# Building the third batch of cross-tile one-hot matrices on the Vector engine instead of the Scalar engine

A Trainium2 kernel in raw Bass, reviewed for correctness before it was run.

## The reference

~~~python
import numpy as np
import jax
import jax.numpy as jnp
def _softmax(x, axis=-1):
    return jax.nn.softmax(x, axis=axis)
def _gelu(x):
    return jax.nn.gelu(x, approximate=True)
def _silu(x):
    return jax.nn.silu(x)
def _sigmoid(x):
    return jax.nn.sigmoid(x)
def _layernorm(x, axis=-1, eps=1e-05):
    m = jnp.mean(x, axis=axis, keepdims=True)
    v = jnp.var(x, axis=axis, keepdims=True)
    return (x - m) / jnp.sqrt(v + eps)
def _scatter_add(tgt, idx, src, axis=0):
    return tgt.at[idx].add(src)
def _segment_sum(src, seg, n):
    return jax.ops.segment_sum(src, seg, n)
kernel_name = 'mk_gps_d1_gnn_r16_01db31'
def setup_inputs(seed: int=0):
    np.random.seed(seed)
    _w = jnp.asarray
    def _rec_inputs():
        import jax
        import jax.numpy as jnp
        _gk = jax.random.key(seed)
        x = -0.0003713 + 1 * jax.random.normal(jax.random.fold_in(_gk, 1), (3125, 256), jnp.float32)
        _s = jax.random.randint(jax.random.fold_in(_gk, 2), (25000,), 0, 3125, jnp.int32)
        _d = jax.random.randint(jax.random.fold_in(_gk, 3), (25000,), 0, 3125, jnp.int32)
        _loop = jnp.arange(3125, dtype=jnp.int32)
        src = jnp.concatenate([_s, _d, _loop])
        dst = jnp.concatenate([_d, _s, _loop])
        _o = jnp.argsort(dst, stable=True)
        src = src[_o]
        dst = dst[_o]
        edge_weight = jax.random.uniform(jax.random.fold_in(_gk, 12), (53125,), jnp.float32, 0.0, 0.999999)
        return (x, src, dst, edge_weight)
    x, src, dst, edge_weight = _rec_inputs()
    def _L0_gnn_setup():
        import jax, jax.numpy as jnp
        import numpy as np
        N_NODES = 3125
        key = jax.random.key(seed)
        k1, k2, k3, k4, k5 = jax.random.split(key, 5)
        x = jax.random.normal(k1, (N_NODES, 256), dtype=jnp.float32)
        edge_row = jax.random.randint(k2, (50000,), 0, N_NODES, dtype=jnp.int32)
        edge_col = jax.random.randint(k3, (50000,), 0, N_NODES, dtype=jnp.int32)
        edge_val = jax.random.uniform(k4, (50000,), dtype=jnp.float32)
        W = jax.random.normal(k5, (256, 256), dtype=jnp.float32) * 0.0625
        b = jnp.zeros((256,), dtype=jnp.float32)
        return {'x': x, 'edge_row': edge_row, 'edge_col': edge_col, 'edge_val': edge_val, 'W': W, 'b': b}
    _L0_gnn_all = _L0_gnn_setup()
    _L0_gnn_in = {k: v for k, v in _L0_gnn_all.items() if k in ('W', 'b')}
    del _L0_gnn_all
    def _L0_mix_setup():
        import jax, jax.numpy as jnp
        import numpy as np
        NHEAD = 8
        ATT_EPS = 1e-06
        LN_EPS = 1e-05
        def _layernorm(x, g, b):
            mu = jnp.mean(x, axis=-1, keepdims=True)
            var = jnp.mean(jnp.square(x - mu), axis=-1, keepdims=True)
            return (x - mu) * jax.lax.rsqrt(var + LN_EPS) * g + b
        key = jax.random.key(seed)
        ks = jax.random.split(key, 7)
        N, L, C = (4, 1024, 256)
        s = 1.0 / np.sqrt(C)
        return {'x': jax.random.normal(ks[0], (N, L, C), jnp.float32), 'Wq': jax.random.normal(ks[1], (C, C), jnp.float32) * s, 'Wk': jax.random.normal(ks[2], (C, C), jnp.float32) * s, 'Wv': jax.random.normal(ks[3], (C, C), jnp.float32) * s, 'Wm': jax.random.normal(ks[4], (C, C), jnp.float32) * s, 'W1': jax.random.normal(ks[5], (2 * C, 2 * C), jnp.float32) * (1.0 / np.sqrt(2 * C)), 'W2': jax.random.normal(ks[6], (2 * C, C), jnp.float32) * (1.0 / np.sqrt(2 * C)), 'g1': jnp.ones((C,), jnp.float32), 'b1': jnp.zeros((C,), jnp.float32), 'g2': jnp.ones((C,), jnp.float32), 'b2': jnp.zeros((C,), jnp.float32)}
    _L0_mix_all = _L0_mix_setup()
    _L0_mix_in = {k: v for k, v in _L0_mix_all.items() if k in ('Wq', 'Wk', 'Wv', 'Wm', 'W1', 'W2', 'g1', 'b1', 'g2', 'b2')}
    del _L0_mix_all
    def _L0_ffn_setup():
        import jax, jax.numpy as jnp
        import numpy as np
        D_MODEL = 256
        N_EXPERTS = 16
        HIDDEN = 512
        SCALE = 0.02
        key = jax.random.key(seed)
        ks = jax.random.split(key, 5)
        x = jax.random.normal(ks[0], (4, 512, D_MODEL), dtype=jnp.float32)
        gate_w = jax.random.normal(ks[1], (D_MODEL, N_EXPERTS), dtype=jnp.float32) * SCALE
        gate_b = jnp.zeros((N_EXPERTS,), dtype=jnp.float32)
        w1 = jax.random.normal(ks[2], (N_EXPERTS, D_MODEL, HIDDEN), dtype=jnp.float32) * SCALE
        w2 = jax.random.normal(ks[3], (N_EXPERTS, D_MODEL, HIDDEN), dtype=jnp.float32) * SCALE
        w3 = jax.random.normal(ks[4], (N_EXPERTS, HIDDEN, D_MODEL), dtype=jnp.float32) * SCALE
        return {'x': x, 'gate_w': gate_w, 'gate_b': gate_b, 'w1': w1, 'w2': w2, 'w3': w3}
    _L0_ffn_all = _L0_ffn_setup()
    _L0_ffn_in = {k: v for k, v in _L0_ffn_all.items() if k in ('gate_w', 'gate_b', 'w1', 'w2', 'w3')}
    del _L0_ffn_all
    return {'x': x, 'src': src, 'dst': dst, 'edge_weight': edge_weight, 'L0_gnn_W': _L0_gnn_in['W'], 'L0_gnn_b': _L0_gnn_in['b'], 'L0_mix_Wq': _L0_mix_in['Wq'], 'L0_mix_Wk': _L0_mix_in['Wk'], 'L0_mix_Wv': _L0_mix_in['Wv'], 'L0_mix_Wm': _L0_mix_in['Wm'], 'L0_mix_W1': _L0_mix_in['W1'], 'L0_mix_W2': _L0_mix_in['W2'], 'L0_mix_g1': _L0_mix_in['g1'], 'L0_mix_b1': _L0_mix_in['b1'], 'L0_mix_g2': _L0_mix_in['g2'], 'L0_mix_b2': _L0_mix_in['b2'], 'L0_ffn_gate_w': _L0_ffn_in['gate_w'], 'L0_ffn_gate_b': _L0_ffn_in['gate_b'], 'L0_ffn_w1': _L0_ffn_in['w1'], 'L0_ffn_w2': _L0_ffn_in['w2'], 'L0_ffn_w3': _L0_ffn_in['w3']}
def reference(x, src, dst, edge_weight, L0_gnn_W, L0_gnn_b, L0_mix_Wq, L0_mix_Wk, L0_mix_Wv, L0_mix_Wm, L0_mix_W1, L0_mix_W2, L0_mix_g1, L0_mix_b1, L0_mix_g2, L0_mix_b2, L0_ffn_gate_w, L0_ffn_gate_b, L0_ffn_w1, L0_ffn_w2, L0_ffn_w3):
    import jax
    import jax.numpy as jnp
    def _L0_gnn_ref(x, edge_row, edge_col, edge_val, W, b):
        import jax, jax.numpy as jnp
        import numpy as np
        N_NODES = 3125
        msgs = edge_val[:, None] * x[edge_col]
        agg = jax.ops.segment_sum(msgs, edge_row, num_segments=N_NODES)
        return jnp.einsum('nf,of->no', agg, W) + b
    def _L0_mix_ref(x, Wq, Wk, Wv, Wm, W1, W2, g1, b1, g2, b2):
        import jax, jax.numpy as jnp
        import numpy as np
        NHEAD = 8
        ATT_EPS = 1e-06
        LN_EPS = 1e-05
        def _layernorm(x, g, b):
            mu = jnp.mean(x, axis=-1, keepdims=True)
            var = jnp.mean(jnp.square(x - mu), axis=-1, keepdims=True)
            return (x - mu) * jax.lax.rsqrt(var + LN_EPS) * g + b
        N, L, C = x.shape
        H = NHEAD
        D = C // H
        q = (x @ Wq).reshape(N, L, H, D)
        k = (x @ Wk).reshape(N, L, H, D)
        v = (x @ Wv).reshape(N, L, H, D)
        Q = jax.nn.elu(q) + 1.0
        K = jax.nn.elu(k) + 1.0
        v = v / L
        KV = jnp.einsum('nshd,nshv->nhdv', K, v)
        Z = 1.0 / (jnp.einsum('nlhd,nhd->nlh', Q, K.sum(axis=1)) + ATT_EPS)
        msg = jnp.einsum('nlhd,nhdv,nlh->nlhv', Q, KV, Z) * L
        msg = msg.reshape(N, L, C) @ Wm
        msg = _layernorm(msg, g1, b1)
        h = jnp.concatenate([x, msg], axis=-1) @ W1
        h = jax.nn.relu(h) @ W2
        msg = _layernorm(h, g2, b2)
        return x + msg
    def _L0_ffn_ref(x, gate_w, gate_b, w1, w2, w3):
        import jax, jax.numpy as jnp
        import numpy as np
        D_MODEL = 256
        N_EXPERTS = 16
        HIDDEN = 512
        SCALE = 0.02
        n_experts = w1.shape[0]
        logits = jnp.einsum('bsd,de->bse', x, gate_w) + gate_b
        probs = jax.nn.softmax(logits, axis=-1)
        top_probs, top_idx = jax.lax.top_k(probs, 2)
        top_probs = top_probs / jnp.sum(top_probs, axis=-1, keepdims=True)
        dispatch = jnp.sum(jax.nn.one_hot(top_idx, n_experts, dtype=x.dtype) * top_probs[..., None], axis=-2)
        h1 = jnp.einsum('bsd,edh->bseh', x, w1)
        h2 = jnp.einsum('bsd,edh->bseh', x, w2)
        hidden = jax.nn.silu(h1) * h2
        expert_out = jnp.einsum('bseh,eho->bseo', hidden, w3)
        return jnp.einsum('bseo,bse->bso', expert_out, dispatch)
    xn = _layernorm(x, axis=-1)
    x = x + _L0_gnn_ref(xn, src, dst, edge_weight, L0_gnn_W, L0_gnn_b) + _L0_mix_ref(xn[None], L0_mix_Wq, L0_mix_Wk, L0_mix_Wv, L0_mix_Wm, L0_mix_W1, L0_mix_W2, L0_mix_g1, L0_mix_b1, L0_mix_g2, L0_mix_b2)[0]
    x = x + _L0_ffn_ref(_layernorm(x, axis=-1)[None], L0_ffn_gate_w, L0_ffn_gate_b, L0_ffn_w1, L0_ffn_w2, L0_ffn_w3)[0]
    return x
_drawn_inputs = setup_inputs
def setup_inputs(seed=0):
    import zlib
    import numpy as np
    out = dict(_drawn_inputs(seed))
    spreads = {'L0_gnn_b': (0.0, 0.1),
     'L0_mix_g1': (1.0, 0.2),
     'L0_mix_b1': (0.0, 0.382),
     'L0_mix_g2': (1.0, 0.2),
     'L0_mix_b2': (0.0, 0.1),
     'L0_ffn_gate_b': (0.0, 0.8)}
    factors = {'L0_ffn_gate_w': 8.0, 'L0_ffn_w1': 8.0, 'L0_ffn_w2': 8.0, 'L0_ffn_w3': 8.0}
    for name, (base, spread) in spreads.items():
        noise = np.random.default_rng([zlib.crc32(name.encode()), seed]).standard_normal(out[name].shape)
        drawn = base * np.exp(spread * noise) if base else spread * noise
        out[name] = jnp.asarray(drawn.astype(out[name].dtype))
    for name, factor in factors.items():
        out[name] = (out[name] * factor).astype(out[name].dtype)
    return out
~~~

## The kernel before

This version passed the check below.

Parts that the change does not touch are left out, as marked.

~~~python
import math
from contextlib import ExitStack
import concourse.bass as bass
from concourse import mybir
ALU = mybir.AluOpType
ACT = mybir.ActivationFunctionType
F32 = mybir.dt.float32
BF16 = mybir.dt.bfloat16
I32 = mybir.dt.int32
AX = mybir.AxisListType.X
DVE = (mybir.EngineType.DVE,)
PE = (mybir.EngineType.PE,)
SP = (mybir.EngineType.SP,)
P = 128
U = 5
LN_EPS = 1e-5
ATT_EPS = 1e-6
HEADS = 8
def gps_layer(nc, x, src, dst, edge_weight, gnn_W, gnn_b, Wq, Wk, Wv, Wm, W1, W2, g1, b1, g2, b2,
              gate_w, gate_b, ew1, ew2, ew3, out):
    N, C = x.shape
    KC = C // P
    NT = -(-N // P)
    LAST = N - (NT - 1) * P
    TURNS = NT // U
    E = src.shape[0]
    NG = 13
    COLS = -(-E // P)
    GE = COLS // NG
    GT = GE
    LAST_ROW = E - (P - 1) * COLS
    BINS = NT
    CROSS = BINS - 1
    STEPS = GT + CROSS
    FIELDS = 7
    LOW = 64
    CH = 8
    CHUNKS = GE // CH
    GC = 4
    EVEN = P - 16
    ROUND = LAST // 16 * 16
    YS = 4
    BATCH = 8
    HOTS = 2 * BATCH
    LEAD = 6
    PAIRS = CROSS // 2
    EVICTS = GT + PAIRS
    RING = 4
    UNITS = GT // 2 + PAIRS
    HID = W1.shape[1]
    HC = HID // P
    NE = gate_w.shape[1]
    EH = ew1.shape[2]
    EHC = EH // P
    ETILES = (2 * N + NE * (P - 1)) // P
    HD = C // HEADS
    HPC = P // HD
    WS = 4
# ... lines 59 to 61 left out
    y_rows = nc.dram_tensor("y_rows", [N, C], F32).ap()
    n3_rows = nc.dram_tensor("n3_rows", [N, C], F32).ap()
    chosen_rows = nc.dram_tensor("chosen_rows", [(2 * NT + ETILES) * P, C], F32).ap()
    with ExitStack() as ctx:
        def sb(name, shape, dt=F32):
            return ctx.enter_context(nc.sbuf_tensor(name, shape, dt))
        def sem(name):
            return ctx.enter_context(nc.semaphore(name))
# ... lines 70 to 74 left out
        ident = sb("ident", [P, P])
        iota = sb("iota", [P, P])
        bin_base = sb("bin_base", [P, CROSS])
        before = sb("before", [P, P])
        after = sb("after", [P, P])
# ... lines 80 to 94 left out
        XK = sb("XK", [P, KC, C])
        keys_sum = sb("keys_sum", [P, C])
        KV = sb("KV", [P, KC, P + 1])
# ... lines 98 to 112 left out
        relu_h = sb("relu_h", [P, HC, 2 * P])
        first_use = sb("first_use", [P, CROSS * P])
        assert 5 * COLS <= CROSS * P
        edge_i = first_use[:, 0:2 * COLS].bitcast(I32).rearrange("p (a c) -> p a c", a=2)
        edge_part = first_use[:, 2 * COLS:4 * COLS].bitcast(I32).rearrange("p (a c) -> p a c", a=2)
        weight_in = first_use[:, 4 * COLS:5 * COLS]
        cross_hots = first_use[:, 0:CROSS * P].rearrange("p (b c) -> p b c", c=P)
        pieces = sb("pieces", [P, COLS // 2, FIELDS, 2], BF16)
        piece = [pieces[:, :, f, :] for f in range(FIELDS)]
# ... lines 122 to 127 left out
        def late(*shape, dt=F32):
            n = math.prod(shape)
            a = count[:, l_at[0]:l_at[0] + n]
            l_at[0] += n
            names = "abcd"[0:len(shape)]
            a = a if dt == F32 else a.bitcast(dt)
            return a if len(shape) == 1 else a.rearrange(f"p ({' '.join(names)}) -> p {' '.join(names)}", **dict(zip(names, shape)))
        logits, gates, slots, slot_parts = late(NT, NE), late(2, NT), late(2, NT, dt=I32), late(2, 2, NT, dt=I32)
        token_tile, token_of = late(ETILES), late(ETILES, dt=I32)
        assert l_at[0] <= 1 + BINS * GE
        in_tile = sb("in_tile", [P, CH // 2, GT, 2], BF16)
        record = [sb(f"record{k}", [P, CH // 2, FIELDS, GT, 2], BF16) for k in range(2)]
        in_slot = [sb(f"in_slot{k}", [P, CH, P], BF16) for k in range(2)]
        place_b = sb("place_b", [P, GE], BF16)
        place_i = sb("place_i", [P, 3, GE], I32)
        place_f = sb("place_f", [P, GE])
        ends = sb("ends", [BINS, 1])
        tile_start = sb("tile_start", [BINS, GT])
        meets = sb("meets", [BINS, GT])
        start_i = sb("start_i", [GT, 4, CROSS], I32)
        tile_no = sb("tile_no", [GT, 1])
        listT = sb("listT", [GT, P])
        met_first = sb("met_first", [GT, CROSS])
        picked = [sb(f"picked{h}", [P, CROSS]) for h in range(2)]
        bin_of = [sb(f"bin_of{h}", [1, GT], I32) for h in range(2)]
        cross_row = [sb(f"cross_row{h}", [1, CROSS], I32) for h in range(2)]
        parts = sb("parts", [P, 3, GT])
        gather_i = [sb(f"gather_i{h}", [P, GT], I32) for h in range(2)]
        listed = [sb(f"listed{h}", [P, 2, GT]) for h in range(2)]
        node, weight = [a[:, 0, :] for a in listed], [a[:, 1, :] for a in listed]
        node_in_bin = [sb(f"node_in_bin{h}", [P, GT]) for h in range(2)]
        hot = sb("hot", [P, HOTS, P])
        at = [0]
        def ring(width, slots_=U, start=None):
            if start is not None:
                at[0] = start
            a = arena[:, at[0]:at[0] + slots_ * width].rearrange("p (s c) -> p s c", c=width)
            at[0] += slots_ * width
            return a
        y_ring = w1[:, :, :].rearrange("p k n -> p (k n)").rearrange("p (s c) -> p s c", c=C)
        keys_of, k_neg = w2[:, :, :], wm[:, :, :]
        assert at[0] <= 2 * GT * C
        n3 = ring(C, NT, NT * C)
        n3T = ring(C, 4)
        assert at[0] <= 2 * GT * C
        e_xT = ring(C, 2, 0)
        e_act = ring(EH, 2)
# ... lines 175 to 182 left out
        e_x = e_space[:, slot_size:slot_size + WS * C].rearrange("p (s c) -> p s c", c=C)
        assert e_end + NT * P <= 2 * GT * C
        in_place = arena[:, e_end:e_end + NT * P].bitcast(BF16).rearrange("p (a t s) -> p a t s", a=2, s=P)
        in_etile = e_space[:, 0:NT * ETILES].bitcast(BF16).rearrange("p (a t n) -> p a t n", a=2, n=ETILES)
# ... lines 187 to 194 left out
        def routing(*shape, dt=F32):
# ... lines 196 to 200 left out
            if len(shape) == 2:
                a = a.rearrange("p (a b) -> p a b", b=shape[1])
            return a if dt == F32 else a.bitcast(dt)
        psum = ctx.enter_context(nc.psum_tensor("psum", [P, 8 * 512], F32))
        bank = [psum[:, i * 512:(i + 1) * 512] for i in range(8)]
        cross_before, ends_col, ends_row, bins_of_tiles, in_order = (
            bank[7][:, 0:BINS], bank[7][0:BINS, 32:33], bank[7][0:GT, 40:40 + BINS], bank[7][:, 72:72 + GT],
            bank[7][:, 104:104 + FIELDS * GT])
        turned_list, picked_list = bank[7][0:GT, 352:352 + P], bank[7][:, 480:480 + CROSS]
        edges_padded, edges_loaded, weights_loaded, first_weights, zero_pad = sem("edges_padded"), sem("edges_loaded"), sem("weights_loaded"), sem("first_weights"), sem("zero_pad")
        gnn_loaded, late_weights = sem("gnn_loaded"), sem("late_weights")
        consts_ready, var_ready, std_ready, xn_ready, y_stored = sem("consts_ready"), sem("var_ready"), sem("std_ready"), sem("xn_ready"), [sem(f"y_stored{h}") for h in range(2)]
        x_loaded = [sem(f"x_loaded{i}") for i in range(TURNS)]
        gnn_turned, gnnT_ready = sem("gnn_turned"), sem("gnnT_ready")
        xn_turned, xnT_kept, y_made, y_kept, k_made, k_exp, k_ready = (
            sem("xn_turned"), sem("xnT_kept"), sem("y_made"), sem("y_kept"), sem("k_made"), sem("k_exp"), sem("k_ready"))
        xk_added, keys_summed, xk_ready, kv_made, kvd_ready = sem("xk_added"), sem("keys_summed"), sem("xk_ready"), sem("kv_made"), sem("kvd_ready")
        base_ready, biases_loaded = sem("base_ready"), sem("biases_loaded")
        counts_ready, prefix_ready, record_ready, reordered, list_ready = sem("counts_ready"), sem("prefix_ready"), sem("record_ready"), sem("reordered"), sem("list_ready")
        hot_ready, met, evicted, rows_named = sem("hot_ready"), sem("met"), sem("evicted"), sem("rows_named")
        scaled = sem("scaled")
        cross_hot_ready, d_root = sem("cross_hot_ready"), sem("d_root")
        list_kept, list_turned, listT_kept, list_picked, picks_kept = (
            sem("list_kept"), sem("list_turned"), sem("listT_kept"), sem("list_picked"), sem("picks_kept"))
        gathered = [[sem(f"gathered{h}_{q}") for q in range(GT // GC)] for h in range(2)]
        places_ready, slot_hot_ready = sem("places_ready"), sem("slot_hot_ready")
        d_q, d_exp, d_elu, d_att, d_msg = sem("d_q"), sem("d_exp"), sem("d_elu"), sem("d_att"), sem("d_msg")
        d_msgT, d_msgT_kept, d_merged, d_n1 = sem("d_msgT"), sem("d_msgT_kept"), sem("d_merged"), sem("d_n1")
        d_n1T, d_n1T_kept, d_hidden, d_relu, d_down, d_down_read = (
            sem("d_n1T"), sem("d_n1T_kept"), sem("d_hidden"), sem("d_relu"), sem("d_down"), sem("d_down_read"))
        d_var, d_std = [sem(f"d_var{n}") for n in range(2)], [sem(f"d_std{n}") for n in range(2)]
        n3_ready, n3_stored, n3_turned, n3T_kept, gated = sem("n3_ready"), sem("n3_stored"), sem("n3_turned"), sem("n3T_kept"), sem("gated")
        logits_neg, exp_ready, choice_counts, choice_prefix, slots_ready = sem("logits_neg"), sem("exp_ready"), sem("choice_counts"), sem("choice_prefix"), sem("slots_ready")
        etiles_made, row_numbers, tile_numbers = sem("etiles_made"), sem("row_numbers"), sem("tile_numbers")
        places_made, tokens_summed, tokens_ready = sem("places_made"), sem("tokens_summed"), sem("tokens_ready")
        e_weights = [sem(f"e_weights{s}") for s in range(WS)]
        e_rows = [sem(f"e_rows{s}") for s in range(WS)]
        e_turned, e_feat, e_h1, e_h2, e_silu, e_hidden, e_out, e_out_sb = (
            sem("e_turned"), sem("e_feat"), sem("e_h1"), sem("e_h2"), sem("e_silu"), sem("e_hidden"), sem("e_out"), sem("e_out_sb"))
        e_saved = [sem(f"e_saved{s}") for s in range(WS)]
        chosen_back, out_ready, out_written = [sem(f"chosen_back{i}") for i in range(TURNS)], sem("out_ready"), sem("out_written")
        def pair_of(i):
            return list(range(2 * i, min(2 * i + 2, NT)))
        def edges_of(a, g, k=None):
            first = g * GE + (0 if k is None else k * CH)
            return a[:, first:first + (GE if k is None else CH)]
        count_begin = count[:, 0:BINS * GE].rearrange("p (b c) -> p b c", c=GE)[:, :, 0]
        count_end = count[:, 1:1 + BINS * GE].rearrange("p (b c) -> p b c", c=GE)[:, :, GE - 1]
        x_tiles = x[0:(NT - 1) * P, :].rearrange("(t p) c -> p t c", p=P)
        def evictions(g, unit):
            return g * EVICTS + (2 * unit + 2 if unit < GT // 2 else GT + unit - GT // 2 + 1)
        def evictions_before(g, unit):
            return evictions(g, unit - RING) if unit >= RING else evictions(g - 1, unit - RING + UNITS)
        def bank_of(g, unit):
            return bank[(g * UNITS + unit) % RING]
        block = ctx.enter_context(nc.Block())
        @block.sync
        def _(sp):
            def load_x(i):
                if i < TURNS - 1:
                    sp.dma_start(agg[:, i * U:(i + 1) * U, :], x_tiles[:, i * U:(i + 1) * U, :]).then_inc(x_loaded[i], 16)
                else:
                    sp.dma_start(agg[:, NT - U:NT - 1, :], x_tiles[:, NT - U:NT - 1, :]).then_inc(x_loaded[i], 16)
                    sp.wait_ge(zero_pad, 1)
# ... lines 265 to 275 left out
            for a, b in ((bias_row[:, 0, :], b2), (bias_row[:, 1, :], gnn_b)):
                sp.dma_start(a, b.rearrange("(a c) -> a c", a=1).to_broadcast([P, C])).then_inc(biases_loaded, 16)
            for a, b in ((wky[:, :, 0:C], Wk), (wv[:, :, :], Wv)):
                sp.dma_start(a, b.rearrange(chunks, p=P)).then_inc(first_weights, 16)
            loads = [(wq[:, :, :], Wq.rearrange(chunks, p=P)), (gw[:, :, :], gate_w.rearrange(chunks, p=P)),
                     (g2r[:, :], g2.rearrange("(a c) -> a c", a=1).to_broadcast([P, C])),
                     (gate_row[:, :], gate_b.rearrange("(a c) -> a c", a=1).to_broadcast([P, NE]))]
            for a, b in loads:
                sp.dma_start(a, b).then_inc(weights_loaded, 16)
# ... lines 285 to 296 left out
            for i in range(TURNS):
                sp.wait_ge(n3_ready, (i + 1) * U)
                if i < TURNS - 1:
                    sp.dma_start(n3_tiles[:, i * U:(i + 1) * U, :], n3[:, i * U:(i + 1) * U, :]).then_inc(n3_stored, 16)
                else:
                    sp.dma_start(n3_tiles[:, i * U:NT - 1, :], n3[:, i * U:NT - 1, :]).then_inc(n3_stored, 16)
                    for first, end in ((0, ROUND), (ROUND, LAST)):
# ... lines 304 to 351 left out
        def _(act):
# ... lines 353 to 358 left out
            def slot_hot(g, k):
# ... lines 360 to 365 left out
                act.activation(in_slot[k % 2][:, :, :], in_slot[k % 2][:, :, :], ACT.Relu, scale=-1.0, bias=1.0).then_inc(slot_hot_ready, 1)
            def cross_hot(g, b):
                act.wait_ge(picks_kept, g + 1)
                if g >= 1:
                    act.wait_ge(met, (g - 1) * STEPS + GT + (b + 1) * BATCH)
                its = slice(b * BATCH, (b + 1) * BATCH)
                for j in range(BATCH):
                    act.activation(cross_hots[:, b * BATCH + j, :], iota[:, :], ACT.Abs, bias=picked[g % 2][:, b * BATCH + j:b * BATCH + j + 1])
                act.drain()
                act.activation(cross_hots[:, its, :], cross_hots[:, its, :], ACT.Relu, scale=-1.0, bias=1.0).then_inc(cross_hot_ready, 1)
            def first_scaled(i):
                act.wait_ge(d_root, i + 1)
                for j in range(len(pair_of(i))):
                    last = act.activation(tok[:, j, :], bank[5][:, j * C:(j + 1) * C], ACT.Identity,
# ... lines 380 to 470 left out
            for g in range(NG):
# ... lines 472 to 491 left out
                if g >= 1:
                    first_scaled(g)
                    n1_turned(g)
                cross_hot(g, 0)
                if more:
                    scale_rows(g + 1, 0)
                cross_hot(g, 1)
                hidden_relu(g, 0)
                if more:
                    scale_rows(g + 1, 1)
                    scale_rows(g + 1, 2)
                if sorts:
                    slot_hot(g + 2, 0)
                hidden_relu(g, 1)
                if more:
                    act.preload_act_table(ACT.Exp)
                    query_exp(g + 1)
                    act.preload_act_table(ACT.Sqrt)
                if sorts:
                    slot_hot(g + 2, 1)
                    slot_hot(g + 2, 2)
                std(1, g)
                cross_hot(g, 2)
                if sorts:
                    slot_hot(g + 2, 3)
                if more:
                    scale_rows(g + 1, 3)
                    scale_rows(g + 1, 4)
                    scale_rows(g + 1, 5)
                    message_turned(g + 1)
            def turned(t):
                act.wait_ge(n3_turned, t + 1)
                if t >= 4:
                    act.wait_ge(gated, t - 3)
                act.activation(n3T[:, t % 4, :], bank[t % 4][:, 0:C], ACT.Copy).then_inc(n3T_kept, 1)
            x_roots(TURNS)
            x_roots(TURNS + 1)
            for i in range(TURNS):
                if 1 <= i < TURNS - 1:
                    x_roots(TURNS + i + 1)
                for t in range(i * U, (i + 1) * U):
                    turned(t)
            act.preload_act_table(ACT.Exp)
            act.wait_ge(logits_neg, 1)
# ... lines 536 to 548 left out
        def _(pool):
# ... lines 550 to 569 left out
            pool.affine_select(out=valid[:, NT - 1:NT], in_=valid[:, NT - 1:NT], compare_op=ALU.is_gt, fill=0.0, base=LAST,
                               pattern=[[0, 1]], channel_multiplier=-1)
            pool.iota(iota[:, :], [[1, P]], base=0, channel_multiplier=0, allow_small_or_imprecise_dtypes=True)
            pool.iota(tile_no[:, :], [[0, 1]], base=0, channel_multiplier=1, allow_small_or_imprecise_dtypes=True)
            pool.drain()
            pool.iota(bin_base[:, :], [[P, CROSS]], base=P, channel_multiplier=0, allow_small_or_imprecise_dtypes=True)
            pool.iota(bin_no[:, :, :], [[1, BINS], [0, GE]], base=0, channel_multiplier=0, allow_small_or_imprecise_dtypes=True)
            pool.iota(tile_of[:, :, :], [[1, GT], [0, 2]], base=0, channel_multiplier=0, allow_small_or_imprecise_dtypes=True)
            pool.iota(tile_start[:, :], [[P, GT]], base=0, channel_multiplier=0, allow_small_or_imprecise_dtypes=True)
            pool.drain().then_inc(consts_ready, 1)
            pool.iota(token[:, :], [[0, NT]], base=0, channel_multiplier=1, allow_small_or_imprecise_dtypes=True)
            pool.iota(iota_b[:, :], [[1, P]], base=0, channel_multiplier=0, allow_small_or_imprecise_dtypes=True)
            for c in range(2):
                pool.iota(tile_twice[:, c, :, :], [[1, NT], [0, 2]], base=1 + c * NT, channel_multiplier=0, allow_small_or_imprecise_dtypes=True)
            pool.iota(spare_row[:, :], [[P, ETILES]], base=2 * NT * P, channel_multiplier=1, allow_small_or_imprecise_dtypes=True)
            pool.wait_ge(biases_loaded, 32)
            pool.tensor_tensor(bias_row[:, 0, :], bias_row[:, 0, :], bias_row[:, 1, :], ALU.add)
# ... lines 587 to 629 left out
        def _(pe):
# ... lines 631 to 763 left out
            def hidden(i, m):
# ... lines 765 to 767 left out
                for k in range(2 * KC):
                    operand = xnT[:, k, 2 * i * P:2 * i * P + w] if k < KC else feat[:, k - KC, 0:w]
                    last = pe.matmul(bank[5 + m // 2][:, m % 2 * w:(m % 2 + 1) * w], w1[:, k, m * P:(m + 1) * P], operand,
                                     start=(k == 0), stop=(k == 2 * KC - 1))
# ... lines 772 to 781 left out
            def beside(g, step):
                sorts, more = g + 2 < NG, g + 1 < NG
                if g == 0 and step == 3:
                    attend(0)
                if step == (9 if g == 0 else 1):
                    turn_tok(g, d_msg, d_msgT)
                if step == 4 and more:
                    turn_list(g + 1)
                if step == (12 if g == 0 else 5):
                    merge(g)
                if step == 13 and more:
                    pick_list(g + 1)
                if step == (19 if g == 0 else 15):
                    turn_tok(g, d_n1, d_n1T)
                if step == (21 if g == 0 else 19):
                    hidden(g, 0)
                if step == 20 and sorts:
                    prefix(g + 2)
                if step == (23 if g == 0 else 21):
                    hidden(g, 1)
                if step == 22:
# ... lines 803 to 820 left out
                    reorder(g + 2, 3)
            def add_up(g):
                h = g % 2
                pe.wait_ge(list_ready, g + 1)
                _, row_of = nc.values_load_multi_w_load_instructions(
                    cross_row[h][0:1, :], engines=PE, min_val=0, max_val=GT - 1,
                    skip_runtime_bounds_check_because="tiles are clipped when the list is made")
                pe.sem_inc(rows_named, 1)
                for t in range(GT):
                    if t % GC == 0:
                        pe.wait_ge(scaled, (g * GT + t) // GC + 1)
                    if t % BATCH == 0:
                        pe.wait_ge(hot_ready, (g * GT + t) // BATCH + 1)
                    if t % 2 == 0 and g * UNITS + t // 2 >= RING:
                        pe.wait_ge(evicted, evictions_before(g, t // 2))
                    pe.matmul(bank_of(g, t // 2)[:, (t % 2) * C:(t % 2 + 1) * C], hot[:, (g * GT + t) % HOTS, :], rows[h][:, t, :],
                              start=True, stop=True).then_inc(met, 1)
                    beside(g, t)
                for b in range(CROSS):
                    unit = GT // 2 + b // 2
                    if b % BATCH == 0:
                        pe.wait_ge(cross_hot_ready, (g * CROSS + b) // BATCH + 1)
                    if b % 2 == 0:
                        pe.wait_ge(evicted, evictions_before(g, unit))
                    pe.matmul(bank_of(g, unit)[:, (b % 2) * C:(b % 2 + 1) * C], cross_hots[:, b, :],
                              rows[h][:, bass.ds(row_of[b], 1), :].rearrange("p t c -> p (t c)"),
                              start=True, stop=True).then_inc(met, 1)
                    beside(g, GT + b)
            pe.wait_ge(weights_loaded, 16 * 8)
            query(0)
            for g in range(NG):
                add_up(g)
            def turn_n3(t):
                pe.wait_ge(n3_ready, t + 1)
                if t >= 4:
                    pe.wait_ge(n3T_kept, t - 3)
                for k in range(KC):
                    last = pe.transpose(bank[t % 4][:, k * P:(k + 1) * P], n3[:, t, k * P:(k + 1) * P], ident[:, :])
                last.then_inc(n3_turned, 1)
            def gate(t):
                pe.wait_ge(n3T_kept, t + 1)
                for k in range(KC):
                    last = pe.matmul(bank[7][:, t * NE:(t + 1) * NE], n3T[:, t % 4, k * P:(k + 1) * P], gw[:, k, :],
# ... lines 864 to 873 left out
            for c in range(2):
                for s in (places_made, row_numbers, tile_numbers):
                    pe.wait_ge(s, c + 1)
                for t in range(NT):
                    tokens = P if t < NT - 1 else LAST
                    last = pe.matmul(bank[6][:, 0:2 * ETILES], in_place[0:tokens, c, t, :],
                                     numbered[0:tokens, c, t, :, :].rearrange("p b n -> p (b n)"),
# ... lines 881 to 927 left out
        def _(dve):
# ... lines 929 to 931 left out
            def x_stats(i):
                if i < TURNS:
                    dve.wait_ge(x_loaded[i], 16 if i < TURNS - 1 else 32)
                i %= TURNS
                for t in range(i * U, (i + 1) * U):
# ... lines 937 to 960 left out
            def add_prefix(g):
                dve.wait_ge(prefix_ready, g + 1)
                dve.scalar_tensor_tensor(places, cross_before.unsqueeze(2).to_broadcast([P, BINS, GE]), -1.0, places,
                                         ALU.add, ALU.add)
                dve.tensor_copy(ends[:, :], ends_col)
# ... lines 966 to 986 left out
            def mark_tiles(g, k):
# ... lines 988 to 990 left out
                two = place_b[:, own].rearrange("p (a b) -> p a b", b=2)
                dve.tensor_tensor(in_tile[:, :, :, :], two.unsqueeze(2).to_broadcast(whole), tile_of[:, :, :].unsqueeze(1).to_broadcast(whole),
                                  ALU.is_equal)
            def make_record(g, k):
                dve.drain()
# ... lines 996 to 1000 left out
                dve.tensor_tensor(record[k % 2][:, :, :, :, :].rearrange("p a f t b -> p a f (t b)"),
                                  tiles.unsqueeze(2).to_broadcast([P, CH // 2, FIELDS, 2 * GT]),
                                  own.unsqueeze(2).to_broadcast([P, CH // 2 * FIELDS, GT, 2]), ALU.mult).then_inc(record_ready, 1)
            def make_records(g, k):
                mark_tiles(g, k)
                make_record(g, k)
            def read_list(g):
# ... lines 1008 to 1016 left out
                dve.tensor_copy(bin_of[h][:, :], bins_of_tiles[0:1, :])
                dve.tensor_copy(start_i[:, 0, :], ends_row[:, 0:CROSS])
            def place_list(g):
                h = g % 2
# ... lines 1021 to 1026 left out
            def clip_starts(g):
                dve.drain()
                dve.tensor_scalar(start_i[:, 2, :], start_i[:, 2, :], 0.0, float(GT), ALU.is_equal, ALU.mult)
                dve.tensor_scalar(cross_row[g % 2][:, :], start_i[0:1, 1, :], float(GT - 1), None, ALU.min)
            def drop_whole(g):
                dve.drain()
                dve.tensor_tensor(start_i[:, 3, :], start_i[:, 1, :], start_i[:, 2, :], ALU.max)
            def mark_starts(g):
                dve.drain()
                dve.tensor_scalar(met_first[:, :], start_i[:, 3, :], tile_no[:, 0:1], None, ALU.is_equal)
                dve.drain().then_inc(list_ready, 1)
            def make_list(g):
                for part in (read_list, place_list, clip_starts, drop_whole, mark_starts):
                    part(g)
            def bins_named(g):
                _, its_bin = nc.values_load_multi_w_load_instructions(
                    bin_of[g % 2][0:1, :], engines=DVE, min_val=0, max_val=BINS - 1,
                    skip_runtime_bounds_check_because="a tile's first edge lies in a bin")
                return its_bin
            def keep_picked(g):
                dve.wait_ge(list_picked, g + 1)
                dve.tensor_tensor(picked[g % 2][:, :], bin_base[:, :], picked_list, ALU.subtract).then_inc(picks_kept, 1)
            def sum_keys(t):
                dve.drain()
                if t == 0:
                    return dve.tensor_copy(keys_sum[:, :], keys_of[:, 0, :])
                n = P if t < NT - 1 else LAST
                return dve.tensor_tensor(keys_sum[0:n, :], keys_sum[0:n, :], keys_of[0:n, t % 4, :], ALU.add)
            def keys(first, end):
                for t in range(first, end):
                    dve.wait_ge(k_exp, t + 1)
                    if t >= 4:
                        dve.wait_ge(xk_added, t - 3)
                    dve.scalar_tensor_tensor(keys_of[:, t % 4, :], bank[t % 4][:, 0:C], 0.0, k_neg[:, t % KC, :], ALU.max, ALU.add).then_inc(k_ready, 1)
                    if t >= 1:
                        sum_keys(t - 1)
                    if t == NT - 1:
                        sum_keys(t).then_inc(keys_summed, 1)
            x_stats(0)
            for i in range(TURNS):
                if i + 1 < TURNS:
                    x_stats(i + 1)
                x_norm(i)
            dve.wait_ge(edges_loaded, 144)
# ... lines 1071 to 1079 left out
            for k in range(2):
                dve.tensor_tensor(weight_in[:, :].rearrange("p (a b) -> p a b", b=2), weight_in[:, :].rearrange("p (a b) -> p a b", b=2), piece[4 + k], ALU.subtract)
                dve.drain()
                dve.tensor_copy(piece[5 + k], weight_in[:, :].rearrange("p (a b) -> p a b", b=2))
# ... lines 1084 to 1116 left out
            def hot_batch(g, t):
                first = (g * GT + t) % HOTS
                dve.tensor_tensor(hot[:, first:first + BATCH, :], iota[:, :].unsqueeze(1).to_broadcast([P, BATCH, P]),
                                  node_in_bin[g % 2][:, t:t + BATCH].unsqueeze(2).to_broadcast([P, BATCH, P]), ALU.is_equal).then_inc(hot_ready, 1)
            def evict_row(g, t, its_bin):
                own = agg[:, bass.ds(its_bin, 1), :].rearrange("p t c -> p (t c)")
# ... lines 1123 to 1180 left out
            def first_root(i):
                pair_root(0, i)
                w = len(pair_of(i))
                dve.scalar_tensor_tensor(stat[:, 0, 0:w, 10], stat[:, 0, 0:w, 6], -1.0, stat[:, 0, 0:w, 9], ALU.mult, ALU.mult).then_inc(d_root, 1)
            def centre(i, j):
                if j == 0:
                    pair_root(1, i)
                if j < len(pair_of(i)):
                    dve.scalar_tensor_tensor(tok[:, j, :], bank[4][:, j * C:(j + 1) * C], stat[:, 1, j, 6:7], g2r[:, :],
                                             ALU.subtract, ALU.mult).then_inc(d_down_read, 1)
            def add_dense(i, j):
                if j < len(pair_of(i)):
# ... lines 1193 to 1196 left out
            def beside(g, step):
# ... lines 1198 to 1210 left out
                if g >= 1 and step == 3 and more:
                    mark_starts(g + 1)
                if step == (13 if g == 0 else 4):
                    pair_stats(0, g, d_merged, 5)
                if step == (14 if g == 0 else 5):
                    pair_moments(0, g)
                if step == (16 if g == 0 else 7):
                    first_root(g)
                if step == 11 and sorts:
# ... lines 1220 to 1262 left out
                if step == 50 and more:
                    message_sums(g + 1)
                if step == 51 and more:
                    message(g + 1, 0)
                if step == 53 and more:
                    message(g + 1, 1)
                if step == 54 and sorts:
                    read_list(g + 2)
                if step == 55 and sorts:
                    place_list(g + 2)
            def add_up(g, its_bin):
                if g == 0:
                    hot_batch(0, 0)
                for step in range(STEPS):
                    ahead = g * STEPS + step + LEAD
                    if ahead % BATCH == 0 and ahead < NG * STEPS and ahead % STEPS < GT:
                        hot_batch(ahead // STEPS, ahead % STEPS)
                    if step < GT:
                        evict_row(g, step, its_bin[step])
                    elif step % 2 == 1:
                        evict_pair(g, (step - GT) // 2)
                    beside(g, step)
                    if g + 1 < NG and step == 34:
                        its_bin = bins_named(g + 1)
                return its_bin
            dve.wait_ge(base_ready, 1)
            its_bin = first_bins
            for g in range(NG):
                its_bin = add_up(g, its_bin)
            dve.drain()
            for i in range(TURNS + 1):
                if i < TURNS:
                    x_stats(TURNS + i)
                if i >= 1:
                    x_root_of(TURNS + i - 1)
                    for t in range((i - 1) * U, i * U):
                        dve.tensor_scalar(n3[:, t, :], agg[:, t, :], x_stat[:, t, 6:7], x_root[:, 1, t:t + 1],
                                          ALU.subtract, ALU.mult).then_inc(n3_ready, 1)
            dve.wait_ge(gated, NT)
            dve.tensor_tensor(logits[:, :, :], bank[7][:, 0:NT * NE].rearrange("p (t e) -> p t e", e=NE),
                              gate_row[:, :].unsqueeze(1).to_broadcast([P, NT, NE]), ALU.add)
            dve.drain()
            top = routing(NT)
            hot1, hot2 = routing(NT, NE), routing(NT, NE)
            cand = routing(NT, NE)
            pick, first, total = routing(NT), routing(NT), routing(NT)
            iota_e = iota[:, 0:NE].unsqueeze(1).to_broadcast([P, NT, NE])
            def wide_of(a):
                return a.unsqueeze(2).to_broadcast([P, NT, NE])
            dve.tensor_reduce(top, logits[:, :, :], AX, ALU.max)
            dve.drain()
            dve.tensor_tensor(logits[:, :, :], logits[:, :, :], wide_of(top), ALU.subtract).then_inc(logits_neg, 1)
            dve.wait_ge(exp_ready, 1)
            dve.tensor_reduce(total, logits[:, :, :], AX, ALU.add)
# ... lines 1317 to 1321 left out
            for c, chosen in ((0, hot1), (1, hot2)):
# ... lines 1323 to 1329 left out
                dve.drain()
                dve.tensor_tensor(chosen, iota_e, wide_of(pick), ALU.is_equal)
                dve.drain()
                if c == 0:
# ... lines 1334 to 1353 left out
            end = run[:, 1:1 + NE * NT].rearrange("p (e t) -> p e t", t=NT)[:, :, NT - 1]
            dve.tensor_tensor(tiny[:, 0, 0:NE], end, begin, ALU.subtract).then_inc(choice_counts, 1)
            dve.wait_ge(choice_prefix, 1)
            tiles_i = routing(NE, dt=I32)
# ... lines 1358 to 1366 left out
            def owners_of(first, end, to):
                whole = [1, end - first, NE]
                dve.tensor_tensor(over[0:1, first:end], tiny[0:1, 2, 0:NE].unsqueeze(1).to_broadcast(whole),
                                  iota[0:1, first:end].unsqueeze(2).to_broadcast(whole), ALU.is_le)
                dve.drain()
# ... lines 1372 to 1465 left out
            for i in range(TURNS):
                dve.wait_ge(chosen_back[i], 16 if i < TURNS - 1 else 48)
                for c in range(2):
                    for j in range(U):
# ... lines 1470 to 1474 left out
_INS = ['x', 'src', 'dst', 'edge_weight', 'L0_gnn_W', 'L0_gnn_b', 'L0_mix_Wq', 'L0_mix_Wk', 'L0_mix_Wv', 'L0_mix_Wm',
        'L0_mix_W1', 'L0_mix_W2', 'L0_mix_g1', 'L0_mix_b1', 'L0_mix_g2', 'L0_mix_b2', 'L0_ffn_gate_w', 'L0_ffn_gate_b',
        'L0_ffn_w1', 'L0_ffn_w2', 'L0_ffn_w3']
_OUTS = [((3125, 256), 'float32')]
def kernel(**inputs):
# ... lines 1480 to 1485 left out
    for name in _INS:
        a = _np.ascontiguousarray(inputs[name])
        arrays[f"in_{name}_dram"] = a
        args.append(nc.dram_tensor(f"in_{name}_dram", a.shape, _mybir.dt.from_np(a.dtype), kind="ExternalInput").ap())
    for i, (shape, dtype) in enumerate(_OUTS):
        dt = _mybir.dt.from_np(_np.dtype(dtype))
        args.append(nc.dram_tensor(f"out_{i}_dram", shape, dt, kind="ExternalOutput").ap())
# ... lines 1493 to 1496 left out
~~~

## The change

Each group builds 24 one-hot matrices for the rows that cross bins, in three batches of eight. The Scalar engine made all three with an Abs pass and a Relu pass. The change hands the third batch to the Vector engine, which makes it with one broadcast `is_equal` from a separately kept, opposite-signed copy of the picks. The batch gets its own semaphore, `last_hot_ready`, and this takes nine activations and a drain off the Scalar queue in every group.

~~~diff
--- before.py
+++ after.py
@@ -148,8 +148,10 @@
         tile_no = sb("tile_no", [GT, 1])
         listT = sb("listT", [GT, P])
         met_first = sb("met_first", [GT, CROSS])
         picked = [sb(f"picked{h}", [P, CROSS]) for h in range(2)]
+        last_picked = [sb(f"last_picked{h}", [P, BATCH]) for h in range(2)]
+        assert CROSS == 3 * BATCH
         bin_of = [sb(f"bin_of{h}", [1, GT], I32) for h in range(2)]
         cross_row = [sb(f"cross_row{h}", [1, CROSS], I32) for h in range(2)]
         parts = sb("parts", [P, 3, GT])
         gather_i = [sb(f"gather_i{h}", [P, GT], I32) for h in range(2)]
@@ -218,9 +220,9 @@
         base_ready, biases_loaded = sem("base_ready"), sem("biases_loaded")
         counts_ready, prefix_ready, record_ready, reordered, list_ready = sem("counts_ready"), sem("prefix_ready"), sem("record_ready"), sem("reordered"), sem("list_ready")
         hot_ready, met, evicted, rows_named = sem("hot_ready"), sem("met"), sem("evicted"), sem("rows_named")
         scaled = sem("scaled")
-        cross_hot_ready, d_root = sem("cross_hot_ready"), sem("d_root")
+        cross_hot_ready, last_hot_ready, d_root = sem("cross_hot_ready"), sem("last_hot_ready"), sem("d_root")
         list_kept, list_turned, listT_kept, list_picked, picks_kept = (
             sem("list_kept"), sem("list_turned"), sem("listT_kept"), sem("list_picked"), sem("picks_kept"))
         gathered = [[sem(f"gathered{h}_{q}") for q in range(GT // GC)] for h in range(2)]
         places_ready, slot_hot_ready = sem("places_ready"), sem("slot_hot_ready")
@@ -510,9 +512,8 @@
                 if sorts:
                     slot_hot(g + 2, 1)
                     slot_hot(g + 2, 2)
                 std(1, g)
-                cross_hot(g, 2)
                 if sorts:
                     slot_hot(g + 2, 3)
                 if more:
                     scale_rows(g + 1, 3)
@@ -838,9 +839,12 @@
                     beside(g, t)
                 for b in range(CROSS):
                     unit = GT // 2 + b // 2
                     if b % BATCH == 0:
-                        pe.wait_ge(cross_hot_ready, (g * CROSS + b) // BATCH + 1)
+                        if b < 2 * BATCH:
+                            pe.wait_ge(cross_hot_ready, 2 * g + b // BATCH + 1)
+                        else:
+                            pe.wait_ge(last_hot_ready, g + 1)
                     if b % 2 == 0:
                         pe.wait_ge(evicted, evictions_before(g, unit))
                     pe.matmul(bank_of(g, unit)[:, (b % 2) * C:(b % 2 + 1) * C], cross_hots[:, b, :],
                               rows[h][:, bass.ds(row_of[b], 1), :].rearrange("p t c -> p (t c)"),
@@ -1044,9 +1048,13 @@
                     skip_runtime_bounds_check_because="a tile's first edge lies in a bin")
                 return its_bin
             def keep_picked(g):
                 dve.wait_ge(list_picked, g + 1)
+                dve.tensor_tensor(last_picked[g % 2][:, :], picked_list[:, 2 * BATCH:CROSS], bin_base[:, 2 * BATCH:CROSS], ALU.subtract)
                 dve.tensor_tensor(picked[g % 2][:, :], bin_base[:, :], picked_list, ALU.subtract).then_inc(picks_kept, 1)
+            def last_hots(g):
+                dve.tensor_tensor(cross_hots[:, 2 * BATCH:CROSS, :], iota[:, :].unsqueeze(1).to_broadcast([P, BATCH, P]),
+                                  last_picked[g % 2][:, :].unsqueeze(2).to_broadcast([P, BATCH, P]), ALU.is_equal).then_inc(last_hot_ready, 1)
             def sum_keys(t):
                 dve.drain()
                 if t == 0:
                     return dve.tensor_copy(keys_sum[:, :], keys_of[:, 0, :])
@@ -1280,8 +1288,10 @@
                     if step < GT:
                         evict_row(g, step, its_bin[step])
                     elif step % 2 == 1:
                         evict_pair(g, (step - GT) // 2)
+                    if step == 42:
+                        last_hots(g)
                     beside(g, step)
                     if g + 1 < NG and step == 34:
                         its_bin = bins_named(g + 1)
                 return its_bin
~~~

## The check

The check is the build for the chip, then a run in the instruction-level simulator with its race detector on. The run must end, and the outputs must be finite and agree with the reference within bounds. The ways it can end:

A. it passes
B. a data race: two accesses to the same memory (SBUF, PSUM or DRAM) that nothing orders, a PSUM bank conflict among them
C. a semaphore race: a wait that different increments can meet, or an increment or clear that is not ordered with a wait and can change what the wait sees
D. deadlock or hang: instructions wait on each other for ever, whether the build finds the cycle, the simulator stops, or the run times out
E. NaN or inf turns up in an output or on the way
F. wrong values: finite, but they differ from the reference by more than the check allows
G. a read of memory that was never written or still holds another tile's data, or an access out of bounds
H. the build refuses the kernel: no space, an operand or instruction that the hardware rules do not allow, or a check of the builder such as low-precision accumulation
I. the chip stops the program with an error

## The review, before the run

The constants are NT = BINS = 25, CROSS = 24, BATCH = 8, GT = 32, STEPS = 56, EVICTS = 44, UNITS = 28, RING = 4 and NG = 13. The new `assert CROSS == 3 * BATCH` holds.

**Semaphore counts.** The Scalar engine now increments `cross_hot_ready` twice per group. After `cross_hot(g, 0)` it is 2g+1, and after `cross_hot(g, 1)` it is 2g+2. The Tensor engine waits for `2 * g + b // BATCH + 1`, which is 2g+1 at b=0 and 2g+2 at b=8. `last_hot_ready` rises once per group from the Vector engine alone, and the wait is `g + 1` at b=16. Both semaphores have one producer. No other wait on `cross_hot_ready` is visible.

**`cross_hots[:, 16:24, :]`, write after read.** `last_hots(g)` writes at Vector step 42. The previous readers are matmuls 48 to 55 of group g-1. By step 42 the Vector engine has evicted group g's rows and pairs 0 to 4, so it must have seen `met` inside group g. `met` rises in Tensor program order, so all of group g-1 has been read. The wait inside `evict_row` is in a left-out part, but the eviction cannot be correct without it.

**First use of that memory.** The batch occupies columns 2048 to 3071 of `first_use`. Only `weight_in` (1664 to 2079) overlaps it. The Vector engine waits for `edges_loaded` and consumes `weight_in` itself in the prologue, with drains after it, so group 0 is safe.

**`last_picked`.** It is written and read by the Vector engine only, and it alternates on g % 2. Between `keep_picked(g)` and `last_hots(g)` lie steps with drains. There is also a round trip from `hot_ready` through the Tensor engine to `met`, so the read follows a completed write. Slot g % 2 is rewritten for g+2 during group g+1, after step 42 of group g.

**`picked`.** It is rewritten for g+1 after `list_picked`. The Tensor engine issues that pick in group g, after waiting for both remaining Scalar batches of group g-1. The Scalar engine no longer reads columns 16 to 23.

**Bank 7.** The new subtraction reads `picked_list` just before the existing one, after the same `list_picked` wait. `picks_kept` stays on the second instruction of an in-order engine. Whatever kept later Tensor writes off the old read therefore covers the new one. Each instruction has one PSUM input, which meets the limit on the Trainium skill's PSUM page.

**Deadlock.** The Tensor engine's b=16 is unit 24. It already needed unit 20 evicted, which is count 37 of the group and is pair 4 at Vector step 41. No wait at Vector step 40 or earlier could depend on Tensor step 48 without deadlocking the old version. Only a wait in `beside(g, 41)` on work after Tensor step 48 could close a new cycle. Apart from `reorder(g + 2, 3)` at step 54, which the Vector engine reads at its own step 54, the visible Tensor side work is in the low twenties and earlier. `last_hots` itself waits on nothing.

**The removed Scalar wait.** `cross_hot(g, 2)` also made the Scalar engine observe `met` at g*STEPS. `scale_rows(g + 1, 3)` and later calls touch the rows buffer of group g-1. The gather that fills those rows must already be ordered after group g-1's reads, and `gathered` carries that order to the Scalar engine. Calls 0 to 2 already ran before the removed wait.

**Values.** The old matrix is Relu(1 - |iota + bin_base - pick|), and the new one is iota == pick - bin_base. Picks are small integers in fp32, selected by a 0/1 matrix, so both give the same one-hot. An unmet bin picks 0, which becomes at most -128 and never matches.

**Build.** Shapes are [128, 8, 128] with the same broadcast form as `hot_batch`. Both SBUF inputs start at partition 0, so the start-quadrant hazard on the VectorE page does not arise. The cost is 64 bytes per partition and one semaphore, to roughly 132.

The least trusted place is the left-out Scalar and `beside` code, which might lean on the removed `met` wait or on the old count of `cross_hot_ready`.

Chances: A 89%, B 4%, C 1%, D 3%, E 0.5%, F 1%, G 0.5%, H 1%, I 0%.

Forecast: A

## The result

The version passed the check. It also gave the right result on a Trainium2 chip.

## An earlier try

An earlier version of this change failed with a data race:

~~~text
PsumBankConflict: PSUM bank conflict (core 0): PE WRITE(psum) and the earlier DVE READ(psum) both use PSUM bank 7, partitions 0-31, and nothing orders them: the earlier instruction is DVE instruction #163 and engine PE is only synchronized with DVE instructions through #162. Two engines may not access one 2048-byte PSUM bank within the same 32-partition quadrant at the same time, reads included and whether or not their bytes overlap (here partitions 0-127 on DVE and 0-127 on PE): the bank is one single-ported RAM per partition and the hardware does not arbitrate. On trn2 the NEFF runs to completion and NRT reports TRAINIUM_NC_ERROR_TYPE_PSUM_COLLISION (NRT_EXEC_COMPLETED_WITH_ERR, code 1004), a colliding read can return corrupted data and a colliding Activation or DVE write is mostly dropped; measured for every pairing of a PE write, an Activation read or write and a DVE read or write in one block, clean across quadrants and across banks. Order the two with a semaphore wait, or put them on different banks. (neuron-cc's scheduler fences such pairs, in a pass concourse does not run; Tile serializes the accesses to each PSUM bank.)
[cut]
~~~

From that version to this one:

~~~diff
--- before.py
+++ after.py
@@ -1043,20 +1043,20 @@
                 for part in (read_list, place_list, clip_starts, drop_whole, mark_starts):
                     part(g)
             def bins_named(g):
                 _, its_bin = nc.values_load_multi_w_load_instructions(
                     bin_of[g % 2][0:1, :], engines=DVE, min_val=0, max_val=BINS - 1,
                     skip_runtime_bounds_check_because="a tile's first edge lies in a bin")
                 return its_bin
             def keep_picked(g):
                 dve.wait_ge(list_picked, g + 1)
+                dve.tensor_tensor(last_picked[g % 2][:, :], picked_list[:, 2 * BATCH:CROSS], bin_base[:, 2 * BATCH:CROSS], ALU.subtract)
                 dve.tensor_tensor(picked[g % 2][:, :], bin_base[:, :], picked_list, ALU.subtract).then_inc(picks_kept, 1)
-                dve.tensor_tensor(last_picked[g % 2][:, :], picked_list[:, 2 * BATCH:CROSS], bin_base[:, 2 * BATCH:CROSS], ALU.subtract)
             def last_hots(g):
                 dve.tensor_tensor(cross_hots[:, 2 * BATCH:CROSS, :], iota[:, :].unsqueeze(1).to_broadcast([P, BATCH, P]),
                                   last_picked[g % 2][:, :].unsqueeze(2).to_broadcast([P, BATCH, P]), ALU.is_equal).then_inc(last_hot_ready, 1)
             def sum_keys(t):
                 dve.drain()
                 if t == 0:
                     return dve.tensor_copy(keys_sum[:, :], keys_of[:, 0, :])
                 n = P if t < NT - 1 else LAST
                 return dve.tensor_tensor(keys_sum[0:n, :], keys_sum[0:n, :], keys_of[0:n, t % 4, :], ALU.add)
~~~

## Which parts matter

Each of these was run through the same check:

- the change without its part at lines 842 to 842 (from `pe.wait_ge(cross_hot_ready, (g * CROSS + b) // BATCH + 1)`) of the kernel before: deadlocked ("DeadlockException: Deadlock detected! / simulate(): machine quiescent with 17 timeline(s) still parked — deadlock: /   core 0 I-11997: parked on SemWait { wait: SyncWait { sync_type: semaphore, id: 140, ant_name: Some("met"), wait_mode: sem_ge_imm, wait_value: Some(50), wait_reg: None }, receive_overhead_ns: 11 }")

## Why

Three of the orderings that the change alters are followed here: the PSUM bank 7 read, the one-hot wait counts, and the reuse of the third batch in `cross_hots`. A run bears on each of the first two.

**Bank 7.** `keep_picked` now issues two Vector reads of `picked_list`. The first fills `last_picked`. The second fills `picked` and carries `.then_inc(picks_kept, 1)`. Other engines learn through that increment that the Vector engine is done with `picked_list`.

The earlier try had the same two lines in the opposite order, so the last read came after the increment. It failed with a PSUM bank conflict on bank 7. The report says PE was synchronized with DVE "only … through #162", while the read was #163. The diff between the two versions moves only that line, so the order decides. The report does not name which Tensor write collided. The bytes need not overlap, because the whole bank counts within a quadrant, as the Trainium skill's page "PSUM — Partial Sum Buffer" also states.

**Wait counts.** The Scalar engine now raises `cross_hot_ready` twice per group, to 2g+1 and 2g+2. The Tensor engine waits for `2 * g + b // BATCH + 1` at b=0 and b=8, and at b=16 for `last_hot_ready` at `g + 1`. Each semaphore has one producer.

With the old line 842 put back, the run deadlocked with a timeline parked on `met` at 50. The counts explain that number:
- The old formula asks for 3 at g=0, b=16, but Scalar gives only 2 in group 0.
- The matmul of cross b raises `met` to 32+b+1, so the Tensor engine stops with `met` at 48.
- The value 50 is the count after b=17, which is pair 8, evicted at Vector step 49 of group 0.
- Scalar's third increment would come from `cross_hot(1, 0)`. In code order that follows `first_scaled(1)`, which waits for `d_root` at 2.
- The second `d_root` comes from `first_root(1)`, at Vector step 7 of group 1, which follows step 49 of group 0.

So the Tensor engine waits for Scalar's third increment, that increment lies behind a wait for a later Vector step, and the Vector engine is held earlier by the Tensor engine. The tool printed one of 17 parked timelines; the other links are counted from the code.

**Placement at step 42.** The Tensor engine at b=16 also needs unit 20 evicted, which is pair 4 at Vector step 41. `last_hots(g)` follows at the next step and has no wait of its own. Placing it at or after pair 8's eviction at step 49 would put the producer behind a wait on its consumer (not run).

**Reuse of `cross_hots[:, 16:24, :]`.** At step 42 the Vector engine has evicted pairs of group g. The matmuls behind them come after every cross matmul of group g-1 in Tensor order. In group 0 the batch starts at column 2048 and overlaps `weight_in` (1664 to 2079), which the Vector engine uses itself in the prologue, with drains after it. The race detector accepted both.

**Values.** `last_picked` is `picked_list` minus `bin_base`, the opposite sign of `picked`, because `is_equal` compares it with `iota` directly. Reusing `picked` unchanged would give wrong one-hots (not run).

The evidence does not settle whether the change saves time, or how the left-out Scalar code stays ordered without the `met` wait that `cross_hot(g, 2)` used to make. It shows only that this passed.

## On a chip

The version also gave the right result on a Trainium2 chip; how often and on which inputs it was run there is not shown. The place to watch is `last_picked`, written and later read by the Vector engine with no semaphore of its own: the Trainium skill's page "VectorE: DVE Perf Modes" says program order alone does not make such a read safe on silicon, and here other Vector instructions, the evictions of pairs 0 to 4 among them, lie between the two; that page measured one intervening Vector op to remove the stale read.

## The review in hindsight

The forecast was right. The deciding step was "`picks_kept` stays on the second instruction of an in-order engine. Whatever kept later Tensor writes off the old read therefore covers the new one." The earlier try, which differs only in that order, failed with exactly the conflict this sentence rules out.

The semaphore count also held: two Scalar increments per group against 2g+1 and 2g+2. The run with the old wait kept shows what a mismatch there costs.

The place it trusted least was the left-out Scalar and `beside` code, with the removed `met` wait. The run raised no complaint there. The line order in `keep_picked` was the place that had already broken once; the review closed it correctly but did not rank it as the most delicate.

## What to carry to other kernels

When an instruction is added beside one that signals completion, check on which side of the increment it lands: a read placed after the increment is not covered by it, and for PSUM the whole bank within the quadrant is at stake, even where the bytes differ. When some of a semaphore's increments move to another engine, recount every wait on it per trip and give the new producer its own semaphore. Then place the new producer in its queue before any wait that depends on its consumer.
